# A change to a kernel

A Trainium2 kernel in raw Bass. Each change is traced through the code before it is run; then its result is given, and at the end why.

## The inputs

From the reference program:

~~~python
kernel_name = 'mk_dlrm_tower_d1_rec_r8_5a60a1'
~~~

The reference program's inputs, by name, type and shape:

~~~text
r_dense_proj: float32 [512, 128]
ids: int32 [512, 26]
tbl_0: float32 [1250, 128]
tbl_1: float32 [12500, 128]
tbl_2: float32 [1000, 128]
tbl_3: float32 [1000, 128]
tbl_4: float32 [1250, 128]
tbl_5: float32 [1250, 128]
tbl_6: float32 [1000, 128]
tbl_7: float32 [1000, 128]
tbl_8: float32 [1000, 128]
tbl_9: float32 [12500, 128]
tbl_10: float32 [125000, 128]
tbl_11: float32 [12500, 128]
tbl_12: float32 [1250, 128]
tbl_13: float32 [12500, 128]
tbl_14: float32 [12500, 128]
tbl_15: float32 [12500, 128]
tbl_16: float32 [1250, 128]
tbl_17: float32 [12500, 128]
tbl_18: float32 [12500, 128]
tbl_19: float32 [1000, 128]
tbl_20: float32 [1250, 128]
tbl_21: float32 [1000, 128]
tbl_22: float32 [1250, 128]
tbl_23: float32 [1000, 128]
tbl_24: float32 [1250, 128]
tbl_25: float32 [1000, 128]
W_top1: float32 [607, 512]
b_top1: float32 [512]
W_top2: float32 [512, 256]
b_top2: float32 [256]
W_top3: float32 [256, 1]
~~~

## The kernel

This version passes the check below.

~~~python
from contextlib import ExitStack
import concourse.bass as bass
from concourse import mybir
F32 = mybir.dt.float32
F32R = mybir.dt.float32r
I32 = mybir.dt.int32
ALU = mybir.AluOpType
ACT = mybir.ActivationFunctionType
P = 128
TILES = 4
D = 128
FEATURES = 26
VECS = FEATURES + 1
NPAIRS = VECS * (VECS - 1) // 2
S = 4
QUAD = P // S
COLS = VECS - 1
GPB = 4
PAIRS = 4
GROUPS = 2 * GPB
PAIR_Q = GROUPS * S
HID1, HID2 = 512, 256
BATCHES = [[0, 1, 4, 5], [9, 10, 11, 12], [13, 14, 15, 16], [17, 18, 19, 20], [22, 24]]
ONEHOT = [f for f in range(FEATURES) if not any(f in b for b in BATCHES)]
NB = len(BATCHES)
NH = len(ONEHOT)
TSLOTS = 3
GSLOTS = 8
ACT_HOT = (1, 0)
HP, HK = 125, 4
KT = -(-COLS // S)
CWIDTH = [min(KT, COLS - KT * c) for c in range(S)]
ONE_ROW = VECS
FEED_AT = [1, 0, 0, 0]
FIRST_FEED = 1
def order_of_work():
    out = [("dense",)]
    feeds = [("batch", t, i) for t in range(TILES) for i in range(NB)]
    for o in range(NH):
        out.append(("hot", o, 0))
        if o >= FIRST_FEED:
            out.append(feeds.pop(0))
        out.append(("hot", o, 1))
    for t in range(TILES):
        mlp = [("l1", t - 1), ("h1t", t - 1), ("l2", t - 1)] if t else []
        work = [("gram", t, 0)] + mlp[:1] + [("gram", t, 1)] + mlp[1:2] + [("gram", t, 2)] + mlp[2:]
        due = [f for f in feeds if f[1] <= t + 1]
        feeds = feeds[len(due):]
        for i in range(FEED_AT[t] - 1):
            out.append(due.pop(0))
        if FEED_AT[t] and due:
            out.append(due.pop(0))
        while work or due:
            if work:
                out.append(work.pop(0))
            if due and (out[-1][0] != "h1t" or len(due) > len(work)):
                out.append(due.pop(0))
        out.append(("gram", t, PAIRS - 1))
    t = TILES - 1
    out += [("l1", t), ("h1t", t), ("l2", t)]
    return out
STEPS = order_of_work()
SERVED = []
for n, s in enumerate(STEPS):
    SERVED.append(s)
    if s[0] == "gram" and STEPS[n + 1][0] != "batch":
        SERVED.append(("split", *s[1:]))
    elif s[0] == "batch" and STEPS[n - 1][0] == "gram":
        SERVED.append(("split", *STEPS[n - 1][1:]))
FILLS = [s for s in STEPS if s[0] in ("dense", "batch") or (s[0] == "hot" and s[2] == 1)]
FILL_OF = {s: i for i, s in enumerate(FILLS)}
LAST_FILL = [max(i for i, s in enumerate(FILLS) if s[0] != "batch" or s[1] == t) for t in range(TILES)]
LAST_HOT = FILL_OF[("hot", NH - 1, 1)]
def banks():
    bank, before, held, current, inside = {}, {}, [None, None], 1, False
    for step in STEPS:
        if step[0] == "hot" and step[2] == 1:
            inside = False
        elif step[0] in ("dense", "batch", "hot"):
            i = FILL_OF[("hot", step[1], 1) if step[0] == "hot" else step]
            if not inside:
                current = 1 - current
            bank[i] = 1 - current if inside else current
            before[i] = held[bank[i]]
            held[bank[i]] = i
            inside = step[0] == "hot"
    return bank, before
BANK, BEFORE = banks()
BY_DVE = [i > LAST_HOT and i % 2 == 0 for i in range(len(FILLS))]
W1_HI_STEPS = [("hot", o, 1) for o in range(3, NH)] + [("gram", 0, u) for u in range(PAIRS)]
W1_LO_STEPS = [("hot", NH - 1, 1)] + [("gram", 0, u) for u in range(PAIRS)]
def spread(steps):
    return {step: [k for k in range(KT) if k * len(steps) // KT == i] for i, step in enumerate(steps)}
W1_HI_AFTER, W1_LO_AFTER = spread(W1_HI_STEPS), spread(W1_LO_STEPS)
W1_LOADS = {o: [k for k in range(KT) if k * (NH - 3) // KT == o - 3] for o in range(3, NH)}
def build(nc, ins, out):
    tables = [ins[f"tbl_{f}"] for f in range(FEATURES)]
    W1, W2 = ins["W_top1"], ins["W_top2"]
    assert all(tables[f].shape[0] == HP * 2 * HK for f in ONEHOT)
    with ExitStack() as ctx:
        def sb(name, shape, dt):
            return ctx.enter_context(nc.sbuf_tensor(name, shape, dt))
        def sem(name):
            return ctx.enter_context(nc.semaphore(name))
        vec = sb("vec", [P, TILES, P, QUAD], F32)
        gathered = sb("gathered", [P, GSLOTS, 4, D], F32)
        dense = sb("dense", [P, TILES, D], F32)
        ids_sb = sb("ids_sb", [P, TILES, FEATURES], I32)
        ident = sb("ident", [P, P], F32)
        row_id_i = sb("row_id_i", [P, 2 * HK], I32)
        row_id = sb("row_id", [P, 2 * HK], F32)
        minus_row_id = sb("minus_row_id", [P, 2 * HK], F32)
        one_col = sb("one_col", [P, 1], F32)
        tab_raw = sb("tab_raw", [P, TSLOTS, 2 * HK * D], F32)
        ids_bc = sb("ids_bc", [P, TSLOTS, TILES * P], I32)
        tab_hi = sb("tab_hi", [P, 2, HK, D], F32R)
        tab_lo = sb("tab_lo", [P, 2, HK, D], F32R)
        hot = sb("hot", [P, 2, HK, TILES * P], F32R)
        w1_raw = sb("w1_raw", [P, KT, HID1], F32)
        w1_hi = sb("w1_hi", [P, KT, HID1], F32R)
        w1_lo = sb("w1_lo", [P, KT, HID1], F32R)
        w1_dense = sb("w1_dense", [P, HID1], F32)
        w1_second = sb("w1_second", [P, HID1], F32)
        w2_sb = sb("w2_sb", [P, 4, HID2], F32)
        b2_sb = sb("b2_sb", [1, HID2], F32)
        ones = sb("ones", [1, P], F32)
        w3_bc = sb("w3_bc", [P, HID2], F32)
        prod = sb("prod", [P, 2, KT, PAIR_Q], F32)
        prod_hi = sb("prod_hi", [P, 2, KT, P], F32R)
        prod_lo = sb("prod_lo", [P, 2, KT, P], F32R)
        h1 = sb("h1", [P, HID1], F32)
        h1t = sb("h1t", [P, 4, P], F32)
        y = sb("y", [P, TILES], F32)
        fill_ps = ctx.enter_context(nc.psum_tensor("fill_ps", [P, 2, 512], F32))
        gram_ps = ctx.enter_context(nc.psum_tensor("gram_ps", [P, 2, 2, 512], F32))
        mlp_ps = ctx.enter_context(nc.psum_tensor("mlp_ps", [P, 512], F32))
        h1t_ps = ctx.enter_context(nc.psum_tensor("h1t_ps", [P, 4, P], F32))
        ids_landed = sem("ids_landed")
        dense_landed = sem("dense_landed")
        w1_landed = [sem(f"w1_landed{k}") for k in range(KT)]
        dense_w1_landed = sem("dense_w1_landed")
        w2_landed = sem("w2_landed")
        w3_landed = sem("w3_landed")
        table_landed = [sem(f"table_landed{i}") for i in range(TSLOTS)]
        bc_landed = [sem(f"bc_landed{i}") for i in range(TSLOTS)]
        batch_landed = [sem(f"batch_landed{i}") for i in range(GSLOTS)]
        ident_zeroed = sem("ident_zeroed")
        ident_made = sem("ident_made")
        row_ids_made = sem("row_ids_made")
        row_ids_cast = sem("row_ids_cast")
        pads_zeroed = sem("pads_zeroed")
        prod_zeroed = sem("prod_zeroed")
        ones_row_set = sem("ones_row_set")
        ones_set = sem("ones_set")
        tab_hi_made = sem("tab_hi_made")
        tab_lo_made = sem("tab_lo_made")
        distance_made = sem("distance_made")
        hot_made_act = sem("hot_made_act")
        hot_made_dve = sem("hot_made_dve")
        hot_used = sem("hot_used")
        fill_made = sem("fill_made")
        fill_copied_act = sem("fill_copied_act")
        fill_copied_dve = sem("fill_copied_dve")
        gram_made = sem("gram_made")
        packed_act = sem("packed_act")
        packed_dve = sem("packed_dve")
        prod_hi_made = sem("prod_hi_made")
        prod_lo_made = sem("prod_lo_made")
        w1_summed = sem("w1_summed")
        w1_hi_made = sem("w1_hi_made")
        w1_lo_made = sem("w1_lo_made")
        l1_made = sem("l1_made")
        h1_made = sem("h1_made")
        h1t_made = sem("h1t_made")
        h1t_copied = sem("h1t_copied")
        l2_made = sem("l2_made")
        y_made = sem("y_made")
        out_written = sem("out_written")
        def fill_copy(copy, step, bank):
            src = fill_ps[:, bank, :]
            if step[0] == "hot":
                return copy(vec[:, :, :, ONEHOT[step[1]] + 1], src.rearrange("p (q t) -> p t q", t=TILES))
            if step[0] == "dense":
                return copy(vec[:, :, :, 0], src.rearrange("p (t q) -> p t q", t=TILES))
            fs = BATCHES[step[2]]
            n, first, by = len(fs), fs[0] + 1, fs[1] - fs[0]
            slots = vec[:, step[1], :, :]
            if all(b - a == by for a, b in zip(fs, fs[1:])):
                return copy(slots[:, :, first:fs[-1] + 2:by].rearrange("p q n -> p n q"),
                            src[:, 0:n * P].rearrange("p (n q) -> p n q", n=n))
            gap = fs[2] - fs[0]
            assert by == 1 and fs == [fs[0], fs[0] + 1, fs[0] + gap, fs[0] + gap + 1]
            return copy(slots[:, :, first:first + 2 * gap].rearrange("p q (a n) -> p a n q", a=2)[:, :, 0:2, :],
                        src.rearrange("p (a n q) -> p a n q", a=2, n=2))
        def wait_copied(eng, i):
            n = sum(BY_DVE[:i + 1])
            eng.wait_ge(fill_copied_act, i + 1 - n)
            if n:
                eng.wait_ge(fill_copied_dve, n)
        def act_hots(o, h):
            return sum(ACT_HOT) * o + sum(ACT_HOT[:h + 1])
        def dve_hots(o, h):
            return HK * (2 * o + h + 1) - act_hots(o, h)
        def hot_order(h):
            return list(range(ACT_HOT[h], HK)) + list(range(ACT_HOT[h]))
        def wait_used(eng, o, h, n):
            if (h, n) == (1, HK - 1):
                eng.wait_ge(fill_made, FILL_OF[("hot", o, 1)] + 1)
            else:
                eng.wait_ge(hot_used, o * (2 * HK - 1) + HK * h + n + 1)
        def pack(copy, i, quadrants):
            for s in quadrants:
                own = gram_ps[QUAD * s:QUAD * s + VECS, i % 2, :, 0:GPB * S * COLS] \
                    .rearrange("p b (g a) -> p b g a", g=GPB)
                to = prod[:, i % 2, :, :].rearrange("p j (b g s) -> p b g j s", b=2, s=S)
                for c in range(S):
                    m = s * COLS + KT * c
                    last = copy(to[QUAD * c:QUAD * c + VECS, :, :, 0:CWIDTH[c], s],
                                own[:, :, :, m:m + CWIDTH[c]])
            return last
        block = ctx.enter_context(nc.Block())
        @block.sync
        def _(sp):
            def load_table(o):
                f = ONEHOT[o]
                if o >= TSLOTS:
                    sp.wait_ge(hot_made_dve, dve_hots(o - TSLOTS, 1))
                    sp.wait_ge(hot_made_act, act_hots(o - TSLOTS, 1))
                sp.dma_start(ids_bc[:, o % TSLOTS, :], ins["ids_t"][f:f + 1, :].to_broadcast([P, TILES * P])) \
                    .then_inc(bc_landed[o % TSLOTS], 16)
                if o >= TSLOTS:
                    sp.wait_ge(tab_lo_made, 2 * (o - TSLOTS + 1))
                src = tables[f].rearrange("(p k) d -> p (k d)", p=HP)
                for a, b in ((0, 112), (112, HP)):
                    sp.dma_start(tab_raw[a:b, o % TSLOTS, :], src[a:b, :]).then_inc(table_landed[o % TSLOTS], 16)
            sp.dma_start(ids_sb[:], ins["ids"].rearrange("(q t) f -> q t f", t=TILES)).then_inc(ids_landed, 16)
            load_table(0)
            sp.dma_start(dense[:], ins["r_dense_proj"].rearrange("(q t) d -> q t d", t=TILES)) \
                .then_inc(dense_landed, 16)
            load_table(1)
            load_table(2)
            sp.dma_start(w1_dense[:], W1[0:D, :]).then_inc(dense_w1_landed, 16)
            sp.dma_start(w1_second[:], W1[D + NPAIRS:D + NPAIRS + D, :]).then_inc(dense_w1_landed, 16)
            for o in range(3, NH):
                load_table(o)
                for k in W1_LOADS[o]:
                    sp.dma_start(w1_raw[:, k, :], ins["w1_pairs"][k]).then_inc(w1_landed[k], 16)
            sp.dma_start(w2_sb[:], W2.rearrange("(k p) n -> p k n", p=P)).then_inc(w2_landed, 16)
            sp.dma_start(b2_sb[:], ins["b_top2"].rearrange("(a n) -> a n", a=1)).then_inc(w2_landed, 16)
            sp.dma_start(w3_bc[:], ins["W_top3"].rearrange("n o -> o n").to_broadcast([P, HID2])) \
                .then_inc(w3_landed, 16)
            sp.wait_ge(y_made, TILES)
            sp.dma_start(out.rearrange("(q t) o -> q (t o)", t=TILES), y[:]).then_inc(out_written, 16)
            sp.wait_ge(out_written, 16)
        @block.gpsimd
        def _(pool):
            nc.gpsimd.memset(ident[:], 0.0).then_inc(ident_zeroed, 1)
            nc.gpsimd.iota(row_id_i[:], pattern=[[1, 2 * HK]], base=0, channel_multiplier=2 * HK) \
                .then_inc(row_ids_made, 1)
            pool.wait_ge(ident_zeroed, 1)
            nc.gpsimd.affine_select(out=ident[:], in_=ident[:], compare_op=ALU.not_equal, fill=1.0, base=0,
                                    pattern=[[-1, P]], channel_multiplier=1).then_inc(ident_made, 1)
            nc.gpsimd.memset(prod[:], 0.0).then_inc(prod_zeroed, 1)
            pool.wait_ge(ids_landed, 16)
            for t in range(TILES):
                for i in range(NB):
                    n = t * NB + i
                    if n >= GSLOTS:
                        old = n - GSLOTS
                        pool.wait_ge(fill_made, FILL_OF[("batch", old // NB, old % NB)] + 1)
                    for j, f in enumerate(BATCHES[i]):
                        pool.indirect_dma_start(
                            out=gathered[:, n % GSLOTS, j, :], out_offset=None, in_=tables[f],
                            in_offset=bass.IndirectOffsetOnAxis(ap=ids_sb[:, t, f:f + 1], axis=0),
                        ).then_inc(batch_landed[n % GSLOTS], 16)
        @block.scalar
        def _(act):
            def half_table(o, h):
                c = 2 * o + h
                act.wait_ge(row_ids_cast, 2)
                act.wait_ge(bc_landed[o % TSLOTS], 16 * (o // TSLOTS + 1))
                act.wait_ge(table_landed[o % TSLOTS], 32 * (o // TSLOTS + 1))
                src = tab_raw[0:HP, o % TSLOTS, h * HK * D:(h + 1) * HK * D].rearrange("p (k d) -> p k d", d=D)
                if o >= 1:
                    wait_used(act, o - 1, h, 0)
                nc.scalar.copy(tab_hi[0:HP, h, :, :], src).then_inc(tab_hi_made, 1)
                if o >= 1 and ACT_HOT[h]:
                    wait_used(act, o - 1, h, HK - 1)
                for j in range(ACT_HOT[h]):
                    k = HK * h + j
                    nc.scalar.activation(hot[0:HP, h, j, :], ids_bc[0:HP, o % TSLOTS, :], ACT.Abs,
                                         bias=minus_row_id[0:HP, k:k + 1]).then_inc(distance_made, 1)
                if ACT_HOT[h]:
                    act.wait_ge(distance_made, act_hots(o, h))
                    act.wait_ge(ones_set, 2)
                for j in range(ACT_HOT[h]):
                    nc.scalar.activation(hot[0:HP, h, j, :], hot[0:HP, h, j, :].bitcast(F32), ACT.Relu,
                                         bias=one_col[0:HP, :], scale=-1.0).then_inc(hot_made_act, 1)
            half_table(0, 0)
            half_table(0, 1)
            for step in SERVED:
                kind = step[0]
                if step in FILL_OF and not BY_DVE[FILL_OF[step]]:
                    i = FILL_OF[step]
                    act.wait_ge(fill_made, i + 1)
                    act.wait_ge(pads_zeroed, 1)
                    fill_copy(nc.scalar.copy, step, BANK[i]).then_inc(fill_copied_act, 1)
                if kind == "hot" and step[1] + 1 < NH:
                    half_table(step[1] + 1, step[2])
                if kind == "gram":
                    _, t, u = step
                    i = PAIRS * t + u
                    act.wait_ge(gram_made, i + 1)
                    if i == 0:
                        act.wait_ge(ones_row_set, 1)
                    if i >= 2:
                        act.wait_ge(prod_lo_made, i - 1)
                        act.wait_ge(prod_hi_made, i - 1)
                    pack(nc.scalar.copy, i, (0, 1)).then_inc(packed_act, 1)
                elif kind == "split":
                    _, t, u = step
                    i = PAIRS * t + u
                    act.wait_ge(packed_act, i + 1)
                    act.wait_ge(packed_dve, i + 1)
                    if t >= 2:
                        act.wait_ge(l1_made, t - 1)
                    nc.scalar.copy(prod_hi[:, t % 2, :, PAIR_Q * u:PAIR_Q * (u + 1)], prod[:, i % 2, :, :]) \
                        .then_inc(prod_hi_made, 1)
                elif kind == "l1":
                    t = step[1]
                    act.wait_ge(l1_made, t + 1)
                    if t >= 1:
                        act.wait_ge(h1t_made, t)
                    nc.scalar.activation(h1[:], mlp_ps[:], ACT.Relu).then_inc(h1_made, 1)
                elif kind == "h1t":
                    t = step[1]
                    act.wait_ge(h1t_made, t + 1)
                    if t >= 1:
                        act.wait_ge(l2_made, t)
                    nc.scalar.copy(h1t[:], h1t_ps[:]).then_inc(h1t_copied, 1)
                for k in W1_HI_AFTER.get(step, ()):
                    act.wait_ge(w1_landed[k], 16)
                    nc.scalar.copy(w1_hi[:, k, :], w1_raw[:, k, :]).then_inc(w1_hi_made, 1)
        @block.vector
        def _(dve):
            nc.vector.memset(ones[:], 1.0).then_inc(ones_set, 1)
            nc.vector.memset(one_col[:], 1.0).then_inc(ones_set, 1)
            dve.wait_ge(row_ids_made, 1)
            nc.vector.tensor_copy(row_id[:], row_id_i[:]).then_inc(row_ids_cast, 1)
            nc.vector.tensor_scalar(minus_row_id[:], row_id_i[:], -1.0, None, ALU.mult).then_inc(row_ids_cast, 1)
            nc.vector.memset(vec[:, :, :, VECS:QUAD], 0.0).then_inc(pads_zeroed, 1)
            dve.wait_ge(prod_zeroed, 1)
            nc.vector.memset(prod[0:QUAD, :, 0, :], 1.0).then_inc(ones_row_set, 1)
            dve.wait_ge(row_ids_cast, 2)
            def half_table(o, h):
                c = 2 * o + h
                dve.wait_ge(bc_landed[o % TSLOTS], 16 * (o // TSLOTS + 1))
                for n, j in enumerate(range(ACT_HOT[h], HK)):
                    k = HK * h + j
                    if o >= 1:
                        wait_used(dve, o - 1, h, n)
                    nc.vector.tensor_scalar(hot[0:HP, h, j, :], ids_bc[0:HP, o % TSLOTS, :],
                                            row_id[0:HP, k:k + 1], None, ALU.is_equal).then_inc(hot_made_dve, 1)
                dve.wait_ge(tab_hi_made, c + 1)
                src = tab_raw[0:HP, o % TSLOTS, h * HK * D:(h + 1) * HK * D].rearrange("p (k d) -> p k d", d=D)
                if o >= 1:
                    wait_used(dve, o - 1, h, HK - 1)
                nc.vector.tensor_tensor(tab_lo[0:HP, h, :, :], src, tab_hi[0:HP, h, :, :].bitcast(F32),
                                        ALU.subtract).then_inc(tab_lo_made, 1)
            half_table(0, 0)
            half_table(0, 1)
            for step in SERVED:
                kind = step[0]
                if step in FILL_OF and BY_DVE[FILL_OF[step]]:
                    i = FILL_OF[step]
                    dve.wait_ge(fill_made, i + 1)
                    fill_copy(nc.vector.tensor_copy, step, BANK[i]).then_inc(fill_copied_dve, 1)
                if kind == "hot":
                    if step[1] + 1 < NH:
                        half_table(step[1] + 1, step[2])
                    elif step[2] == 1:
                        dve.wait_ge(dense_w1_landed, 32)
                        nc.vector.tensor_tensor(w1_dense[:], w1_dense[:], w1_second[:], ALU.add) \
                            .then_inc(w1_summed, 1)
                elif kind == "gram":
                    _, t, u = step
                    i = PAIRS * t + u
                    dve.wait_ge(gram_made, i + 1)
                    if i == 0:
                        dve.wait_ge(ones_row_set, 1)
                    if i >= 2:
                        dve.wait_ge(prod_hi_made, i - 1)
                        dve.wait_ge(prod_lo_made, i - 1)
                    pack(nc.vector.tensor_copy, i, (2, 3)).then_inc(packed_dve, 1)
                elif kind == "split":
                    _, t, u = step
                    i = PAIRS * t + u
                    dve.wait_ge(prod_hi_made, i + 1)
                    if t >= 2:
                        dve.wait_ge(l1_made, t - 1)
                    cols = slice(PAIR_Q * u, PAIR_Q * (u + 1))
                    nc.vector.tensor_tensor(prod_lo[:, t % 2, :, cols], prod[:, i % 2, :, :],
                                            prod_hi[:, t % 2, :, cols].bitcast(F32), ALU.subtract) \
                        .then_inc(prod_lo_made, 1)
                elif kind == "l2":
                    t = step[1]
                    dve.wait_ge(l2_made, t + 1)
                    if t == 0:
                        dve.wait_ge(w3_landed, 16)
                    nc.vector.scalar_tensor_tensor(out=mlp_ps[:, 0:HID2], in0=mlp_ps[:, 0:HID2], scalar=0.0,
                                                   in1=w3_bc[:], op0=ALU.max, op1=ALU.mult,
                                                   accum_out=y[:, t:t + 1]).then_inc(y_made, 1)
                for k in W1_LO_AFTER.get(step, ()):
                    dve.wait_ge(w1_hi_made, k + 1)
                    nc.vector.tensor_tensor(w1_lo[:, k, :], w1_raw[:, k, :], w1_hi[:, k, :].bitcast(F32),
                                            ALU.subtract).then_inc(w1_lo_made, 1)
        @block.tensor
        def _(pe):
            for step in STEPS:
                kind = step[0]
                if kind in ("dense", "hot", "batch"):
                    i = FILL_OF[("hot", step[1], 1) if kind == "hot" else step]
                    if BEFORE[i] is not None and not (kind == "hot" and step[2] == 1):
                        wait_copied(pe, BEFORE[i])
                    into = fill_ps[:, BANK[i], :]
                    if kind == "hot":
                        _, o, h = step
                        c = 2 * o + h
                        pe.wait_ge(tab_hi_made, c + 1)
                        for n, j in enumerate(hot_order(h)):
                            if j < ACT_HOT[h]:
                                pe.wait_ge(hot_made_act, act_hots(o, h) - (ACT_HOT[h] - 1 - j))
                            else:
                                pe.wait_ge(hot_made_dve, dve_hots(o, h) - (HK - 1 - j))
                            nc.tensor.matmul(into, tab_hi[0:HP, h, j, :], hot[0:HP, h, j, :],
                                             start=(h == 0 and n == 0), stop=False)
                        pe.wait_ge(tab_lo_made, c + 1)
                        for n, j in enumerate(hot_order(h)):
                            used = nc.tensor.matmul(into, tab_lo[0:HP, h, j, :], hot[0:HP, h, j, :],
                                                    start=False, stop=(h == 1 and n == HK - 1))
                            used.then_inc(fill_made if (h, n) == (1, HK - 1) else hot_used, 1)
                        continue
                    if kind == "dense":
                        pe.wait_ge(ident_made, 1)
                        pe.wait_ge(dense_landed, 16)
                        vectors = [dense[:, t, :] for t in range(TILES)]
                    else:
                        n, size = step[1] * NB + step[2], len(BATCHES[step[2]])
                        pe.wait_ge(batch_landed[n % GSLOTS],
                                   16 * sum(len(BATCHES[k % NB]) for k in range(n % GSLOTS, n + 1, GSLOTS)))
                        vectors = [gathered[:, n % GSLOTS, j, :] for j in range(size)]
                    for j, v in enumerate(vectors):
                        last = nc.tensor.transpose(into[:, j * P:(j + 1) * P], v, ident[:])
                    last.then_inc(fill_made, 1)
                elif kind == "gram":
                    _, t, u = step
                    i = PAIRS * t + u
                    if u == 0:
                        wait_copied(pe, LAST_FILL[t])
                    if i == 0:
                        pe.wait_ge(pads_zeroed, 1)
                    if i >= 2:
                        pe.wait_ge(packed_act, i - 1)
                        pe.wait_ge(packed_dve, i - 1)
                    for g in range(GROUPS):
                        q0 = PAIR_Q * u + S * g
                        b, gb = g // GPB, g % GPB
                        last = nc.tensor.matmul(gram_ps[:, i % 2, b, gb * S * COLS:(gb + 1) * S * COLS],
                                                vec[:, t, q0:q0 + S, :].rearrange("p q n -> p (q n)"),
                                                vec[:, t, q0:q0 + S, 0:COLS], start=True, stop=True)
                    last.then_inc(gram_made, 1)
                elif kind == "l1":
                    t = step[1]
                    pe.wait_ge(w1_summed, 1)
                    if t >= 1:
                        pe.wait_ge(y_made, t)
                    nc.tensor.matmul(mlp_ps[:], vec[:, t, :, 0], w1_dense[:], start=True, stop=False)
                    pe.wait_ge(w1_lo_made, KT)
                    pe.wait_ge(prod_lo_made, PAIRS * (t + 1))
                    for k in range(KT):
                        hi, lo = prod_hi[:, t % 2, k, :], prod_lo[:, t % 2, k, :]
                        nc.tensor.matmul(mlp_ps[:], hi, w1_hi[:, k, :], start=False, stop=False)
                        nc.tensor.matmul(mlp_ps[:], hi, w1_lo[:, k, :], start=False, stop=False)
                        last = nc.tensor.matmul(mlp_ps[:], lo, w1_hi[:, k, :], start=False, stop=(k == KT - 1))
                    last.then_inc(l1_made, 1)
                elif kind == "h1t":
                    t = step[1]
                    pe.wait_ge(h1_made, t + 1)
                    if t >= 1:
                        pe.wait_ge(h1t_copied, t)
                    for k in range(4):
                        last = nc.tensor.transpose(h1t_ps[:, k, :], h1[:, k * P:(k + 1) * P], ident[:])
                    last.then_inc(h1t_made, 1)
                elif kind == "l2":
                    t = step[1]
                    o = mlp_ps[:, 0:HID2]
                    pe.wait_ge(w2_landed, 32)
                    pe.wait_ge(ones_set, 1)
                    pe.wait_ge(h1_made, t + 1)
                    nc.tensor.matmul(o, ones[:], b2_sb[:], start=True, stop=False)
                    pe.wait_ge(h1t_copied, t + 1)
                    for k in range(4):
                        last = nc.tensor.matmul(o, h1t[:, k, :], w2_sb[:, k, :], start=False, stop=(k == 3))
                    last.then_inc(l2_made, 1)
def pair_rows(np, w1, b1):
    laid = np.zeros((KT, P, w1.shape[1]), w1.dtype)
    row = D
    for m in range(VECS):
        for n in range(m + 1, VECS):
            laid[m % KT, QUAD * (m // KT) + n] = w1[row]
            row += 1
    laid[0, ONE_ROW] = b1
    return laid
def kernel(**inputs):
    import numpy as np
    import concourse.bacc as bacc
    from concourse.bass_utils import run_bass_kernel_spmd as run
    nc = bacc.Bacc("TRN2", target_bir_lowering=False, num_devices=1)
    arrays, aps = {}, {}
    laid_out = {name: np.ascontiguousarray(a) for name, a in inputs.items()}
    laid_out["ids_t"] = np.ascontiguousarray(laid_out["ids"].T)
    laid_out["w1_pairs"] = pair_rows(np, laid_out["W_top1"], laid_out["b_top1"])
    for name, a in laid_out.items():
        arrays[f"in_{name}"] = a
        aps[name] = nc.dram_tensor(f"in_{name}", a.shape, mybir.dt.from_np(a.dtype), kind="ExternalInput").ap()
    out = nc.dram_tensor("out_y", (TILES * P, 1), F32, kind="ExternalOutput").ap()
    build(nc, aps, out)
    r = run(nc, [arrays], core_ids=[0])
    return r.results[0]["out_y"]
~~~

## The check

Each version is built for the chip and then run in the instruction-level simulator with its race detector on. The run must end, and the outputs must be finite and agree with the reference within bounds. A version can fail by a data race, a semaphore race, a deadlock, NaN or inf, wrong values, a read of memory that it has not written, or a refusal by the build. The simulator fills memory that was never written with NaN and refuses most reads of bytes that still belong to an earlier tile.

## Change 1, to the kernel above

~~~diff
--- before.py
+++ after.py
@@ -42,8 +42,11 @@
             out.append(feeds.pop(0))
         out.append(("hot", o, 1))
     for t in range(TILES):
-        mlp = [("l1", t - 1), ("h1t", t - 1), ("l2", t - 1)] if t else []
-        work = [("gram", t, 0)] + mlp[:1] + [("gram", t, 1)] + mlp[1:2] + [("gram", t, 2)] + mlp[2:]
+        l1, h1t, l2 = [[("l1_dense", t - 1), ("l1", t - 1, 0)], [("h1t", t - 1, 0)],
+                       [("l2_bias", t - 1), ("l2", t - 1, 0)]] if t else [[], [], []]
+        work = [("gram", t, 0)] + l1 + [("gram", t, 1)] + h1t + [("gram", t, 2)]
+        if t < TILES - 1:
+            work += l2
         due = [f for f in feeds if f[1] <= t + 1]
         feeds = feeds[len(due):]
         for i in range(FEED_AT[t] - 1):
@@ -53,11 +56,12 @@
         while work or due:
             if work:
                 out.append(work.pop(0))
-            if due and (out[-1][0] != "h1t" or len(due) > len(work)):
+            if due and out[-1][0] not in ("l1_dense", "l2_bias"):
                 out.append(due.pop(0))
         out.append(("gram", t, PAIRS - 1))
     t = TILES - 1
-    out += [("l1", t), ("h1t", t), ("l2", t)]
+    out += [("l1_dense", t), *l2, ("l1", t, 0), ("l1", t, 1), ("h1t", t, 0), ("l2_bias", t), ("h1t", t, 1),
+            ("l2", t, 0), ("l2", t, 1)]
     return out
 STEPS = order_of_work()
 SERVED = []
@@ -85,6 +89,8 @@
             held[bank[i]] = i
             inside = step[0] == "hot"
     return bank, before
+def parts(t):
+    return 2 if t == TILES - 1 else 1
 BANK, BEFORE = banks()
 BY_DVE = [i > LAST_HOT and i % 2 == 0 for i in range(len(FILLS))]
 W1_HI_STEPS = [("hot", o, 1) for o in range(3, NH)] + [("gram", 0, u) for u in range(PAIRS)]
@@ -124,6 +130,9 @@
         w2_sb = sb("w2_sb", [P, 4, HID2], F32)
         b2_sb = sb("b2_sb", [1, HID2], F32)
         ones = sb("ones", [1, P], F32)
+        ones_r = sb("ones_r", [1, P], F32R)
+        b2_hi = sb("b2_hi", [1, HID2], F32R)
+        b2_lo = sb("b2_lo", [1, HID2], F32R)
         w3_bc = sb("w3_bc", [P, HID2], F32)
         prod = sb("prod", [P, 2, KT, PAIR_Q], F32)
         prod_hi = sb("prod_hi", [P, 2, KT, P], F32R)
@@ -141,6 +150,8 @@
         dense_w1_landed = sem("dense_w1_landed")
         w2_landed = sem("w2_landed")
         w3_landed = sem("w3_landed")
+        b2_landed = sem("b2_landed")
+        b2_split = sem("b2_split")
         table_landed = [sem(f"table_landed{i}") for i in range(TSLOTS)]
         bc_landed = [sem(f"bc_landed{i}") for i in range(TSLOTS)]
         batch_landed = [sem(f"batch_landed{i}") for i in range(GSLOTS)]
@@ -197,6 +208,11 @@
             eng.wait_ge(fill_copied_act, i + 1 - n)
             if n:
                 eng.wait_ge(fill_copied_dve, n)
+        def l1_part(t, p):
+            if parts(t) == 1:
+                return mlp_ps[:], slice(0, HID1)
+            n = HID1 // parts(t)
+            return fill_ps[:, p, 0:n], slice(p * n, (p + 1) * n)
         def act_hots(o, h):
             return sum(ACT_HOT) * o + sum(ACT_HOT[:h + 1])
         def dve_hots(o, h):
@@ -246,7 +262,7 @@
                 for k in W1_LOADS[o]:
                     sp.dma_start(w1_raw[:, k, :], ins["w1_pairs"][k]).then_inc(w1_landed[k], 16)
             sp.dma_start(w2_sb[:], W2.rearrange("(k p) n -> p k n", p=P)).then_inc(w2_landed, 16)
-            sp.dma_start(b2_sb[:], ins["b_top2"].rearrange("(a n) -> a n", a=1)).then_inc(w2_landed, 16)
+            sp.dma_start(b2_sb[:], ins["b_top2"].rearrange("(a n) -> a n", a=1)).then_inc(b2_landed, 16)
             sp.dma_start(w3_bc[:], ins["W_top3"].rearrange("n o -> o n").to_broadcast([P, HID2])) \
                 .then_inc(w3_landed, 16)
             sp.wait_ge(y_made, TILES)
@@ -327,17 +343,19 @@
                     nc.scalar.copy(prod_hi[:, t % 2, :, PAIR_Q * u:PAIR_Q * (u + 1)], prod[:, i % 2, :, :]) \
                         .then_inc(prod_hi_made, 1)
                 elif kind == "l1":
-                    t = step[1]
-                    act.wait_ge(l1_made, t + 1)
-                    if t >= 1:
+                    _, t, p = step
+                    act.wait_ge(l1_made, t + p + 1)
+                    if t >= 1 and p == 0:
                         act.wait_ge(h1t_made, t)
-                    nc.scalar.activation(h1[:], mlp_ps[:], ACT.Relu).then_inc(h1_made, 1)
+                    bank, cols = l1_part(t, p)
+                    nc.scalar.activation(h1[:, cols], bank, ACT.Relu).then_inc(h1_made, 1)
                 elif kind == "h1t":
-                    t = step[1]
-                    act.wait_ge(h1t_made, t + 1)
-                    if t >= 1:
+                    _, t, p = step
+                    act.wait_ge(h1t_made, t + p + 1)
+                    if t >= 1 and p == 0:
                         act.wait_ge(l2_made, t)
-                    nc.scalar.copy(h1t[:], h1t_ps[:]).then_inc(h1t_copied, 1)
+                    ks = slice(4 // parts(t) * p, 4 // parts(t) * (p + 1))
+                    nc.scalar.copy(h1t[:, ks, :], h1t_ps[:, ks, :]).then_inc(h1t_copied, 1)
                 for k in W1_HI_AFTER.get(step, ()):
                     act.wait_ge(w1_landed[k], 16)
                     nc.scalar.copy(w1_hi[:, k, :], w1_raw[:, k, :]).then_inc(w1_hi_made, 1)
@@ -382,6 +400,13 @@
                         dve.wait_ge(dense_w1_landed, 32)
                         nc.vector.tensor_tensor(w1_dense[:], w1_dense[:], w1_second[:], ALU.add) \
                             .then_inc(w1_summed, 1)
+                        dve.wait_ge(ones_set, 2)
+                        dve.wait_ge(b2_landed, 16)
+                        nc.vector.tensor_copy(ones_r[:], ones[:]).then_inc(b2_split, 1)
+                        nc.vector.tensor_copy(b2_hi[:], b2_sb[:]).then_inc(b2_split, 1)
+                        dve.wait_ge(b2_split, 2)
+                        nc.vector.tensor_tensor(b2_lo[:], b2_sb[:], b2_hi[:].bitcast(F32), ALU.subtract) \
+                            .then_inc(b2_split, 1)
                 elif kind == "gram":
                     _, t, u = step
                     i = PAIRS * t + u
@@ -402,7 +427,7 @@
                     nc.vector.tensor_tensor(prod_lo[:, t % 2, :, cols], prod[:, i % 2, :, :],
                                             prod_hi[:, t % 2, :, cols].bitcast(F32), ALU.subtract) \
                         .then_inc(prod_lo_made, 1)
-                elif kind == "l2":
+                elif kind == "l2" and step[2] == parts(step[1]) - 1:
                     t = step[1]
                     dve.wait_ge(l2_made, t + 1)
                     if t == 0:
@@ -469,39 +494,57 @@
                                                 vec[:, t, q0:q0 + S, :].rearrange("p q n -> p (q n)"),
                                                 vec[:, t, q0:q0 + S, 0:COLS], start=True, stop=True)
                     last.then_inc(gram_made, 1)
-                elif kind == "l1":
+                elif kind == "l1_dense":
                     t = step[1]
                     pe.wait_ge(w1_summed, 1)
-                    if t >= 1:
+                    if parts(t) == 1 and t >= 1:
                         pe.wait_ge(y_made, t)
-                    nc.tensor.matmul(mlp_ps[:], vec[:, t, :, 0], w1_dense[:], start=True, stop=False)
+                    for p in range(parts(t)):
+                        if parts(t) > 1:
+                            wait_copied(pe, max(i for i in BANK if BANK[i] == p))
+                        bank, cols = l1_part(t, p)
+                        nc.tensor.matmul(bank, vec[:, t, :, 0], w1_dense[:, cols], start=True, stop=False)
+                elif kind == "l1":
+                    _, t, p = step
+                    bank, cols = l1_part(t, p)
+                    pe.wait_ge(w1_hi_made, KT)
                     pe.wait_ge(w1_lo_made, KT)
+                    pe.wait_ge(prod_hi_made, PAIRS * (t + 1))
+                    for k in range(KT):
+                        hi = prod_hi[:, t % 2, k, :]
+                        nc.tensor.matmul(bank, hi, w1_hi[:, k, cols], start=False, stop=False)
+                        nc.tensor.matmul(bank, hi, w1_lo[:, k, cols], start=False, stop=False)
                     pe.wait_ge(prod_lo_made, PAIRS * (t + 1))
                     for k in range(KT):
-                        hi, lo = prod_hi[:, t % 2, k, :], prod_lo[:, t % 2, k, :]
-                        nc.tensor.matmul(mlp_ps[:], hi, w1_hi[:, k, :], start=False, stop=False)
-                        nc.tensor.matmul(mlp_ps[:], hi, w1_lo[:, k, :], start=False, stop=False)
-                        last = nc.tensor.matmul(mlp_ps[:], lo, w1_hi[:, k, :], start=False, stop=(k == KT - 1))
+                        last = nc.tensor.matmul(bank, prod_lo[:, t % 2, k, :], w1_hi[:, k, cols],
+                                                start=False, stop=(k == KT - 1))
                     last.then_inc(l1_made, 1)
                 elif kind == "h1t":
-                    t = step[1]
-                    pe.wait_ge(h1_made, t + 1)
-                    if t >= 1:
+                    _, t, p = step
+                    pe.wait_ge(h1_made, t + p + 1)
+                    if t >= 1 and p == 0:
                         pe.wait_ge(h1t_copied, t)
-                    for k in range(4):
+                    for k in range(4 // parts(t) * p, 4 // parts(t) * (p + 1)):
                         last = nc.tensor.transpose(h1t_ps[:, k, :], h1[:, k * P:(k + 1) * P], ident[:])
                     last.then_inc(h1t_made, 1)
+                elif kind == "l2_bias":
+                    t = step[1]
+                    pe.wait_ge(b2_split, 3)
+                    if parts(t) == 1:
+                        pe.wait_ge(h1_made, t + 1)
+                    else:
+                        pe.wait_ge(y_made, t)
+                    nc.tensor.matmul(mlp_ps[:, 0:HID2], ones_r[:], b2_hi[:], start=True, stop=False)
+                    nc.tensor.matmul(mlp_ps[:, 0:HID2], ones_r[:], b2_lo[:], start=False, stop=False)
                 elif kind == "l2":
-                    t = step[1]
-                    o = mlp_ps[:, 0:HID2]
-                    pe.wait_ge(w2_landed, 32)
-                    pe.wait_ge(ones_set, 1)
-                    pe.wait_ge(h1_made, t + 1)
-                    nc.tensor.matmul(o, ones[:], b2_sb[:], start=True, stop=False)
-                    pe.wait_ge(h1t_copied, t + 1)
-                    for k in range(4):
-                        last = nc.tensor.matmul(o, h1t[:, k, :], w2_sb[:, k, :], start=False, stop=(k == 3))
-                    last.then_inc(l2_made, 1)
+                    _, t, p = step
+                    pe.wait_ge(w2_landed, 16)
+                    pe.wait_ge(h1t_copied, t + p + 1)
+                    for k in range(4 // parts(t) * p, 4 // parts(t) * (p + 1)):
+                        last = nc.tensor.matmul(mlp_ps[:, 0:HID2], h1t[:, k, :], w2_sb[:, k, :],
+                                                start=False, stop=(k == 3))
+                    if p == parts(t) - 1:
+                        last.then_inc(l2_made, 1)
 def pair_rows(np, w1, b1):
     laid = np.zeros((KT, P, w1.shape[1]), w1.dtype)
     row = D
~~~

### Trace

1. The hunks in the diff's order.
   - `order_of_work`: l1 becomes `l1_dense` + `l1`, and l2 becomes `l2_bias` + `l2`. Tile 2's l2 moves after gram (3,3), the batch gating changes, and the tail is split in two parts.
   - `parts(t)`: 2 for t = 3, else 1.
   - New SBUF `ones_r`, `b2_hi`, `b2_lo`; new semaphores `b2_landed`, `b2_split`.
   - `l1_part`: tile 3 uses `fill_ps` banks 0 and 1, 256 columns each.
   - SP: b2 now increments `b2_landed`.
   - ACT: l1 and h1t by part (`h1`, `h1t_ps`, `h1t`).
   - DVE: splits b2; l2 is served only on the last part.
   - PE: `l1_dense`, reordered l1, h1t by part, `l2_bias`, l2 by part.

2. Step order. For t = 3, `due` is empty, since t = 2 already took every feed with `f[1] <= 3`. The tail reads gram (3,3), l1_dense 3, l2_bias 2, l2 (2,0), l1 (3,0), l1 (3,1), h1t (3,0), l2_bias 3, h1t (3,1), l2 (3,0), l2 (3,1). The name `l2` after the loop holds tile 2's list, so `*l2` is right. For t < 3 the list `work` ends with l2, never with l1_dense or l2_bias, so the `while` ends. The split of gram (3,3) lands directly after it, because the next step is not a batch. All batches of t are still out before gram (t+1, 0).

3. Space. `vec` 65536, `gathered` 16384, the three `w1` arrays 43008, `hot` 16384, `tab_raw` 12288 and the rest give about 202004 bytes per partition before. The new tiles add 512 + 1024 + 1024, making 204564. The usable space is about 208 KiB, so about 8 KiB stay free. PSUM is unchanged.

4. b2. Who fills the new operands before PE reads them? DVE, at hot (NH-1,1), waits `ones_set` 2 and `b2_landed` 16, writes `ones_r` and `b2_hi` (`b2_split` 1, 2), waits 2, and writes `b2_lo` (3). PE waits `b2_split` 3. Both F32R matmul operands are written as F32R by DVE. SP issues the b2 load after table loads that depend only on earlier halves, so DVE's wait forms no cycle. `w2_landed` now receives 16 only, and PE waits 16.

5. l1 for t = 0..2. `l1_dense` writes `mlp_ps` after `y_made` t; the F32R matmuls add. `w1_hi_made` 7, `w1_lo_made` 7, `prod_hi_made` and `prod_lo_made` 4(t+1) cover the operands. `l1_made` reaches 1, 2, 3 and ACT waits t + 0 + 1. Closed.

6. l1 for t = 3. Does it overwrite a fill bank still being copied? `wait_copied(pe, max(i for i in BANK if BANK[i] == p))` counts all copies up to the last fill in that bank, on both engines. Part 0 is `fill_ps[:, 0, 0:256]`, part 1 is `fill_ps[:, 1, 0:256]`. `l1_made` becomes 4 and 5; ACT waits 4 and 5. While ACT reads bank 0 for part 0, PE writes bank 1. Different banks, so this closes cleanly, including both `start=True` groups being open at once.

7. `mlp_ps` in the tail. l2_bias 2 waits `h1_made` 3, the Relu that read it. l2 (2,0) increments `l2_made` to 3, DVE makes `y_made` 3, and l2_bias 3 waits `y_made` 3. The last l2 increments `l2_made` to 4, which DVE awaits at l2 (3,1), since `parts(3) - 1` is 1. The group is bias hi with start, bias lo, k = 0..3 with stop at 3. Order holds.

8. `h1` and `h1t` in SBUF. ACT's Relu for (3,0) waits `h1t_made` 3, so tile 2's transposes have read `h1`. Part 1 writes columns 256:512 while PE reads 0:256; disjoint. ACT's copy (3,0) waits `l2_made` 3 before replacing `h1t`. l2 (3,0) reads `h1t[:, 0:2]` after `h1t_copied` 4; ACT then writes 2:4. Disjoint again.

9. `h1t_ps`. It is [P, 4, 128] F32, 4 × 128 × 4 = 2048 bytes: one PSUM bank. PE on h1t (3,0) waits `h1_made` 4 and `h1t_copied` 3, writes columns 0:256, and `h1t_made` becomes 4. PE on h1t (3,1) runs `pe.wait_ge(h1_made, t + p + 1)`, which is 5, and `if t >= 1 and p == 0:` leaves out the copied wait for p = 1. It then writes columns 256:512 on all partitions.
   ACT's order is Relu (3,0), Relu (3,1) giving `h1_made` 5, then `nc.scalar.copy(h1t[:, ks, :], h1t_ps[:, ks, :])` for p = 0 with wait `h1t_made` 4.
   Is that copy ordered before the transposes of part 1? `h1_made` 5 is raised by the Relu before the copy, not by the copy. l2_bias 3, between them on PE, waits only `y_made` 3. `h1t_copied` 4 is first awaited at l2 (3,0), after the transposes. In the other direction the copy waits 4, while part 1 raises `h1t_made` to 5. Neither side holds the other.

10. Does the disjoint column range save it? The Trainium skill's PSUM page says that a TensorE write and a ScalarE read of one bank × quadrant at the same time raise `PSUM_COLLISION`, also at disjoint columns, and that guarding goes by bank and quadrant. Both accesses cover all four quadrants. In time they start together: `h1_made` 5 releases PE's transposes just as ACT moves on to the copy, whose `h1t_made` 4 was likely raised during Relu (3,1). The old code ordered the whole bank through `h1t_made` and `h1t_copied`.

11. Remaining places. The final copy for p = 1 waits `h1t_made` 5, with no later writer of the bank. DVE and ACT skip the kinds `l1_dense` and `l2_bias`. Counts balance, no wait exceeds what is produced and the waits form no cycle, so no hang appears.

12. Weighing. Values, counts, space and order hold elsewhere. The fault is the unordered pair on the single bank of `h1t_ps`: PE transposes of k = 2, 3 against ACT's copy of k = 0, 1 for tile 3. Bytes are disjoint, so the forecast rests on the bank rule, which the check names. A bank conflict is expected to be reported first; should it go unseen, the values would agree.

Verdict before the run: it fails with a data race (chance of passing: 17 in 100).

### Result

The version failed with a data race.

~~~text
PsumBankConflict: PSUM bank conflict (core 0): PE WRITE(h1t_ps) and the earlier Activation READ(h1t_ps) both use PSUM bank 7, partitions 0-31, and nothing orders them: the earlier instruction is Activation instruction #214 and engine PE is only synchronized with Activation instructions through #213.
Prior Instruction I-797 : ACT TensorCopy wait:S[l2_made]>=3 out=[dt.float32@h1t_set:[[512, 128], [1, 256]]] in=[dt.float32@h1t_ps_set:[[512, 128], [1, 256]]]  update:S[h1t_copied]++1
Current Instruction I-1958 :  PE Matmult wait:S[h1_made]>=5 out=[dt.float32@h1t_ps_set+256:[[512, 128], [1, 128]]] in=[dt.float32@ident_set:[[128, 128], [1, 128]], dt.float32@h1_set+256:[[512, 128], [1, 128]]] start_tensor_calc=True stop_tensor_calc=True is_transpose=True tile_size=(128, 128) tile_position=(0, 0) 
~~~

## Trying a fix

Step 9 found this pair: I-797, Activation #214, is the h1t (3,0) copy waiting `l2_made` 3; I-1958 is the part 1 transpose waiting `h1_made` 5, whose Relu is #213. Bank 7 holds `h1t_ps`. PE must wait for `h1t_copied` 4 before part 1.

~~~diff
--- before.py
+++ after.py
@@ -523,6 +523,6 @@
                     _, t, p = step
                     pe.wait_ge(h1_made, t + p + 1)
-                    if t >= 1 and p == 0:
-                        pe.wait_ge(h1t_copied, t)
+                    if t >= 1:
+                        pe.wait_ge(h1t_copied, t + p)
                     for k in range(4 // parts(t) * p, 4 // parts(t) * (p + 1)):
                         last = nc.tensor.transpose(h1t_ps[:, k, :], h1[:, k * P:(k + 1) * P], ident[:])
~~~

Part 0 of tile 3 still waits 3; part 1 now waits 4, the increment of the copy that reads the bank. That copy needs only `h1t_made` 4 and `l2_made` 3, both raised earlier on PE, so no cycle forms. Tiles 0 to 2 keep their counts and no space is added. A second hidden fault in the split tail is the remaining risk, and looks small. Chance of passing: 91 in 100.

The patched version passed the check.

The run confirms that the wait for `h1t_copied` 4 ends the conflict, and the check found no second fault behind it; the patched version was not run on a chip. The patch cures the fault. It gives up the overlap of part 1's transposes with ACT's copy of part 0. "PE must wait" is too strong: a bank that is free by then would also do for part 1, and so would a copy of part 0 that waits for `h1t_made` 5.

## Why change 1 failed

The deciding rule is the Trainium skill's, on its PSUM page: a TensorE write and a ScalarE read of one bank and quadrant that overlap in time collide at disjoint columns too. So part 1 needs an order against the copy of part 0, or a bank of its own.

In the passing kernel one copy read the whole bank, and `pe.wait_ge(h1t_copied, t)` held the next tile's transposes behind it.

On a chip, accesses that overlap in time would raise `PSUM_COLLISION`, and the read could return wrong data; not run there.

The trace in hindsight. The forecast was right. Steps 9 and 10 decided it, the one with the missing order and the other with the bank rule.

Step 2 is false in "For t < 3 the list `work` ends with l2": at t = 0 the `l2` list is empty and `work` ends with gram (0,2). Its conclusion that the `while` ends still holds, since that is neither l1_dense nor l2_bias. Step 9 is inexact in "waits only `y_made` 3": l2_bias 3 also waits `b2_split` 3, which DVE raises and which does not order ACT's copy. Step 12 is false in "which the check names": the check lists a data race but no bank rule. None of these changes the verdict.

Step 10's timing, "likely raised during Relu (3,1)", is a guess that the verdict did not need. The first result shows no output values; the patched version keeps the new tiles and the b2 split and passed, which shows that the tiles fit, though not the byte sum of step 3.

To carry over. Whenever two engines access one PSUM bank and quadrant, as when a tile that one fills and another empties is cut into parts, check that the two accesses are ordered, one way or the other, even at disjoint columns.
